# A change to a kernel

A Trainium2 kernel in raw Bass. Each change is traced through the code before it is run; then its result is given, and at the end why.

## The inputs

From the reference program:

~~~python
kernel_name = 'mk_prb_d1_jaxref_r4_0d889c'
_drawn_inputs = setup_inputs
def setup_inputs(seed: int=0):
    np.random.seed(seed)
    _w = jnp.asarray
    def _L0_attn_setup():
        import jax, jax.numpy as jnp
        import numpy as np
        B, S, E, H = (2, 512, 512, 16)
        NOPE, ROPE, VD = (128, 64, 128)
        QH = NOPE + ROPE
        LORA = 128
        ROPE_THETA = 10000.0
        EPS = 1e-06
        def _rope(xp, cos, sin):
            d2 = xp.shape[-1] // 2
            x1, x2 = (xp[..., :d2], xp[..., d2:])
            return jnp.concatenate([x1 * cos - x2 * sin, x2 * cos + x1 * sin], axis=-1)
        key = jax.random.key(seed)
        ks = jax.random.split(key, 5)
        sd = lambda n: 1.0 / np.sqrt(n)
        return {'x': jax.random.normal(ks[0], (B, S, E), jnp.float32), 'wq': jax.random.normal(ks[1], (E, H * QH), jnp.float32) * sd(E), 'wkv_a': jax.random.normal(ks[2], (E, LORA + ROPE), jnp.float32) * sd(E), 'wkv_b': jax.random.normal(ks[3], (LORA, H * (NOPE + VD)), jnp.float32) * sd(LORA), 'wo': jax.random.normal(ks[4], (H * VD, E), jnp.float32) * sd(H * VD), 'kv_norm_scale': jnp.ones((LORA,), jnp.float32)}
    _L0_attn_in = _L0_attn_setup()
    def _L0_ffn_setup():
        import math
        import jax, jax.numpy as jnp
        import numpy as np
        DIM = 512
        RANK = 8
        B, T = (4, 1024)
        def _orthogonal(key, n):
            a = jax.random.normal(key, (n, n), dtype=jnp.float32)
            q, r = jnp.linalg.qr(a)
            q = q * jnp.sign(jnp.diagonal(r))[None, :]
            return q
        key = jax.random.key(seed)
        kx, kf = jax.random.split(key)
        x = jax.random.normal(kx, (B, T, DIM), dtype=jnp.float32)
        fkeys = jax.random.split(kf, RANK)
        factors = jnp.stack([_orthogonal(fkeys[r], DIM) * (r + 1) ** (-0.5) for r in range(RANK)])
        bias = jnp.zeros((DIM,), dtype=jnp.float32)
        return {'x': x, 'factors': factors, 'bias': bias}
    _L0_ffn_in = _L0_ffn_setup()
    _d = {'L0_attn_x': _L0_attn_in['x'], 'L0_attn_wq': _L0_attn_in['wq'], 'L0_attn_wkv_a': _L0_attn_in['wkv_a'], 'L0_attn_wkv_b': _L0_attn_in['wkv_b'], 'L0_attn_wo': _L0_attn_in['wo'], 'L0_attn_kv_norm_scale': _L0_attn_in['kv_norm_scale'], 'L0_ffn_factors': _L0_ffn_in['factors'], 'L0_ffn_bias': _L0_ffn_in['bias']}
    _x0 = _d['L0_attn_x']
    _d['L0_attn_x'] = jax.random.normal(jax.random.fold_in(jax.random.key(seed), 1), (1, 2048, 512), dtype=_x0.dtype)
    del _x0
    return _d
def setup_inputs(seed=0):
    import zlib
    import numpy as np
    out = dict(_drawn_inputs(seed))
    spreads = {'L0_attn_kv_norm_scale': (1.0, 0.2), 'L0_ffn_bias': (0.0, 0.1)}
    factors = {}
    for name, (base, spread) in spreads.items():
        noise = np.random.default_rng([zlib.crc32(name.encode()), seed]).standard_normal(out[name].shape)
        drawn = base * np.exp(spread * noise) if base else spread * noise
        out[name] = jnp.asarray(drawn.astype(out[name].dtype))
    for name, factor in factors.items():
        out[name] = (out[name] * factor).astype(out[name].dtype)
    return out
~~~

## The kernel

This version passes the check below. Parts that the changes do not touch are left out, as marked.

~~~python
from contextlib import ExitStack
import numpy as np
import concourse.bass as bass
from concourse import mybir
F32, F32R = mybir.dt.float32, mybir.dt.float32r
F16, BF16 = mybir.dt.float16, mybir.dt.bfloat16
ALU = mybir.AluOpType
ACT = mybir.ActivationFunctionType
AX_X = mybir.AxisListType.X
P = 128
S, E, H = 2048, 512, 16
NOPE, ROPE, VD, LORA, RANK = 128, 64, 128, 128, 8
QH, HALF = NOPE + ROPE, ROPE // 2
CH = 512
NT, NC, KE, QT = S // P, S // CH, E // P, CH // P
NP = NT // 2
SCALE = QH ** -0.5
NEG = -1.0e30
XS, VS, KS, WS, PS, BACK = 2.0 ** 10, 2.0 ** 12, 2.0 ** 8, 2.0 ** 15, 2.0 ** 15, 2.0 ** -14
RS = XS * WS * BACK
# ... lines 21 to 26 left out
NU = NC * H
# ... lines 28 to 32 left out
SBANKS, OB, MB = 4, 4, 5
MBANKS = 3
NEX, NST = 4, 8
# ... lines 36 to 46 left out
FIRST = [sum(QT * (chunk(m) + 1) for m in range(i)) for i in range(NU + 1)]
PIECES = FIRST[NU]
# ... lines 49 to 52 left out
def rows_done(R):
    i, r = divmod(R, QT)
# ... lines 55 to 57 left out
def value_tiles(i, r):
    if not 1 <= i <= NU:
        return range(0)
    n = QT * (chunk(i - 1) + 1)
    c = chunk(i) if i < NU else 0
    cuts = (0, 0, 0, 0, n) if c == 0 else (0, 0, 0, n // 2, n) if c == 1 else (0, 0, n // 3, 2 * n // 3, n)
# ... lines 64 to 71 stand in the diff
        if i == SQUARED + 1:
            out.append(("nf", 0))
        if i and i % 2 == 0 and i + 2 < H:
            out.append(("nrm", i + 2))
    if i == NU - 1:
        out += [("out", (i - 2) * QT + t) for t in range(QT) if r == 3]
    elif 2 <= i:
        out.append(("out", (i - 2) * QT + r))
    if r == 0:
        if i % 2 and i + 2 < H:
            out.append(("tq", i + 2))
        if i // H == NC - 1 and i + 1 < NU and (i + 1) % H:
            out.append(("parts", i + 1))
# ... lines 85 to 97 stand in the diff
        if H <= i <= NU:
            out.append(("den", i - 1))
        if i // H < NC - 1 and i + 1 < NU and (i + 1) % H:
# ... lines 101 to 107 stand in the diff
            out.append(("pe", e))
    if value_tiles(i, r):
        out.append(("pv", (i - 1, value_tiles(i, r))))
# ... lines 111 to 117 stand in the diff
        if i % 2 and i + 3 < H:
            out += [("sq0", i + 3), ("sqk", i + 3)]
        if 4 <= i + 3 <= H + 2:
            out.append(("sv", i + 3))
    if r == 3:
        if 1 <= i < H:
            out.append(("den", i - 1))
        if i < H:
            out += [("sqv", i), ("sqo", i)]
        if i % 2 and i + 3 < H:
            out.append(("sq1", i + 3))
    if 1 <= i < SQUARED:
        out.append(("fac", KE + (i - 1) * QT + r))
    for n, kind in enumerate(("sqf", None, "ffh", "ffl")):
        if i == SQUARED + n and kind:
            out.append((kind, r))
    for k in range(NC):
        if i == (k * H + 1 if k else 0):
            out.append(("bias", k * QT + r))
    return out
IN_BANKS = ("q", "pe", "tkv", "wvo", "tq", "wabs", "out", "ffn")
SOON = {"nv": 0, "nf": 1, "out": 2, "tq": 3, "q": 4, "nrm": 5}
def bank_order():
    pre = []
    for t in range(NT + 4):
        if t == 0:
            pre.append(("na", 0))
        if t < NT:
# ... lines 146 to 161 stand in the diff
    ctx = ExitStack()
    with ctx:
        def sb(name, shape, dt):
            return ctx.enter_context(nc.sbuf_tensor(name, shape, dt))
# ... lines 166 to 169 left out
        vH = sb("vH", [P, NT, LORA], F16)
        vL = sb("vL", [P, NT, LORA], F16)
# ... lines 172 to 174 left out
        ex = sb("ex", [P, NEX, CH], F32)
# ... lines 176 to 186 left out
        sqs = sb("sqs", [P, E + P], BF16)
        nrm = sb("nrm", [P, 4], F32)
# ... lines 189 to 195 stand in the diff
        nv = sb("nv", [P, 2], F32)
        vtot = sb("vtot", [P, H, 6], F32)
# ... lines 198 to 202 left out
        rot = sb("rot", [P, 2, CH], F32)
# ... lines 204 to 207 left out
        nm = sb("nm", [P, 4], F32)
# ... lines 209 to 215 left out
        head = sb("head", [P, 1], F32)
        stats = sb("stats", [P, NT, 6], F32)
        mv = sb("mv", [P, NT, 2], F32)
        rstd = sb("rstd", [P, 3, NT], F32)
        ssq = sb("ssq", [P, 3, NT], F32)
        ps = ctx.enter_context(nc.psum_tensor("ps", [P, 8, CH], F32))
        q = sb("q", [P, 2, 3, CH], F16)
        with ExitStack() as stage_one:
            bias_sb = stage_one.enter_context(nc.sbuf_tensor("bias_all", [P, E], F32))
            ropen = stage_one.enter_context(nc.sbuf_tensor("ropen", [P, NT, 3, HALF], F32))
# ... lines 226 to 233 left out
        with nc.sbuf_tensor("early", [P, 2, 4, 2, KE, CH], F16) as region:
            early = [region[:, 0, 0, :, :, :], region[:, 0, 1, :, :, :], region[:, 1, 3, :, :, :]]
        pT = sb("pT", [P, 2, 2 * NT, CH], F16)
        acc_st = st[:, :, :, :, :].rearrange("p s t a n -> p (s t a n)").bitcast(F32).rearrange(
# ... lines 238 to 244 stand in the diff
        xT_d = nc.dram_tensor("x_t", [NC - 1, P, 2 * KE, CH], F16).ap()
        names = [
# ... lines 247 to 251 left out
            "v_kT", "v_ff", "v_scl", "v_na", "v_aroot", "v_froot", "v_lat", "v_nf", "v_fmax", "v_fsc", "v_nrm",
            "v_nv", "v_vroot", "v_vw", "v_vinv", "v_vsc", "v_w2", "v_rd",
            "v_fourth", "v_prod", "v_root", "v_inv", "v_tau", "v_scale", "v_tq_hi", "v_tq", "v_tkv_hi", "v_tkv", "v_wabs_hi", "v_wabs", "v_wvo_hi",
# ... lines 255 to 261 stand in the diff
        z = {n: ctx.enter_context(nc.semaphore("s_" + n)) for n in names}
        pre_uses, body_uses = bank_order()
# ... lines 264 to 272 left out
        def norm_sums(kind, n):
            if (kind, n) in use:
                return bank((kind, n))[:, 0:4]
            return ps[:, OB, {"nrm": slice(0, 4), "nv": slice(4, 6), "nf": slice(8, 12)}[kind]]
# ... lines 277 to 297 left out
        def pair(i):
            return i % H // 2
# ... lines 300 to 303 left out
        def _(e):
# ... lines 305 to 316 left out
            def outputs_bank_left():
                last = [k for k, b in zip(pre_uses, bank_of) if b == OB][-1]
                e.wait_ge(z["v_" + last[0]], count(last))
            def wq_transpose(h):
                b = free_bank(("tq", h))
                e.wait_ge(z[f"d_wq{h % 2}"], 16 * (h // 2 + 1))
                for k4 in range(KE):
                    ins = e.transpose(b[:, k4 * P:(k4 + 1) * P], wsq[:, h % 2, k4, :], ident[:, :])
                ins.then_inc(z["p_tq"], 1)
            def kv_transpose(m):
                b = free_bank(("tkv", m))
                if m < H:
                    e.wait_ge(z["g_sk"], m // 2 + 1)
                    ins = e.transpose(b[:, 0:P], wsk[:, m % 4, :], ident[:, :])
                if m >= 3:
                    e.wait_ge(z["g_sv"], m - 2)
                    ins = e.transpose(b[:, P:2 * P], wsv[:, m % 2, :], ident[:, :])
                ins.then_inc(z["p_tkv"], 1)
# ... lines 335 to 347 left out
            def w_abs(h):
                b = free_bank(("wabs", h))
                e.wait_ge(z["v_tq"], h + 1)
                e.wait_ge(z["v_tkv"], h + 1)
                for k4 in range(KE):
                    cols = slice(k4 * P, (k4 + 1) * P)
                    ins = three(b[:, cols], [wX[:, a, cols] for a in range(2)], [wKV[:, a, 0:P] for a in range(2)])
                ins.then_inc(z["p_wabs"], 1)
# ... lines 356 to 396 left out
            def q_latent(i):
                b = free_bank(("q", i))
                if i < H:
                    e.wait_ge(z["v_wabs"], i + 1)
                else:
                    e.wait_ge(z[f"d_lA{i % 2}"], 16 * ((i - H) // 2 + 1))
                    if i % H == 0:
                        e.wait_ge(z["d_xT"], 32 * (i // H))
                for k4 in range(KE):
                    ins = three(b, [wA[:, i % 2, a, k4 * P:(k4 + 1) * P] for a in range(2)],
                                [xT[:, a, k4, :] for a in range(2)], k4 == 0, k4 == KE - 1)
                ins.then_inc(z["p_q"], 1)
# ... lines 409 to 418 left out
            def scores(i, r, p):
# ... lines 420 to 425 left out
                if n == 2:
                    e.wait_ge(z["v_kva"], NP)
                    e.wait_ge(z["a_kk"], NP)
# ... lines 429 to 439 left out
            def values(i, part):
# ... lines 441 to 444 left out
                elif part.start == 0:
                    e.wait_ge(z["g_vL"], NP)
# ... lines 447 to 471 left out
            def fill(kind, n):
                if kind == "q":
                    q_latent(n)
                elif kind == "pe":
                    q_rope(n)
                elif kind == "pv":
                    values(*n)
                elif kind == "out":
                    head_output(n)
                elif kind == "wvo":
                    w_vo(n)
                elif kind == "tq":
                    wq_transpose(n)
                elif kind == "tkv":
                    kv_transpose(n)
                elif kind == "wabs":
                    w_abs(n)
                elif kind == "ffn":
                    ffn(n)
                elif kind == "nrm":
                    norm((kind, n), ("a_sqp", "a_sq0", "a_sq1", "a_r8"), nrm[:, :])
                elif kind == "nv":
                    norm((kind, n), ("a_sqv", "a_sqo"), nv[:, :])
                elif kind == "nf":
                    e.wait_ge(z["a_sqf"], KE)
                    norm((kind, n), (), nrf[:, :])
            e.wait_ge(z["g_const"], 1)
            for t in range(NT + 4):
                p = t // 2
                if t == 0:
                    norm(("na", 0), ("a_sqa",), nra[:, :])
                if t < NT:
# ... lines 504 to 521 stand in the diff
                    scores(0, 0, 1)
            for i in range(NU + 2):
                for r in range(QT):
                    if i < NU:
                        for p in range(2 if i == 0 and r == 0 else 0, chunk(i) + 1):
                            scores(i, r, p)
                    for kind, n in fills(i, r):
                        fill(kind, n)
        @block.scalar
        def _(e):
            def normalize(t):
# ... lines 533 to 535 left out
                e.activation(xn[:, t % 2, :], x_in(tile(t)), ACT.Identity, bias=rstd[:, 2, t:t + 1],
                             scale=rstd[:, 1, t:t + 1]).then_inc(z["a_xn"], 1)
            def norm_scale(p2):
                ts = slice(2 * p2, 2 * p2 + 2)
                e.wait_ge(z["v_var"], p2 + 1)
                e.activation(rstd[:, 0, ts], mv[:, ts, 1], ACT.Sqrt, bias=eps[:, 0:1],
                             scale=XS ** -2).then_inc(z["a_sd"], 1)
# ... lines 543 to 576 left out
            def squares(kind, i):
# ... lines 578 to 589 left out
                if kind == "sqk":
# ... lines 591 to 595 left out
                    e.activation(nrm[:, 3:4], rows[:, 1:2], ACT.Square).then_inc(z["a_r8"], 1)
            def factor_squares(k4):
                e.wait_ge(z["g_fac"], ADDS)
                e.wait_ge(z["a_sq"], NT)
# ... lines 600 to 602 left out
            def w_pe(i):
                e.wait_ge(z["v_tau"], i // 2 + 1)
# ... lines 605 to 607 left out
                e.activation(by4(wP[:, 0, :]), wsp[:, :, :], ACT.Identity, bias=eps[:, 2:3],
                             scale=scales[:, i // 2, 4:5]).then_inc(z["a_wpe"], 1)
            def w_o(h):
                e.wait_ge(z["d_wo"], 16 * (h + 1))
# ... lines 612 to 614 left out
                e.wait_ge(z["v_vw"], h + 1)
# ... lines 616 to 627 left out
            def q_latent(i):
                e.wait_ge(z["p_q"], i + 1)
                e.activation(q[:, i % 2, 0, :], bank(("q", i)), ACT.Copy, scale=BACK).then_inc(z["a_q"], 1)
            def rope_parts(i):
# ... lines 632 to 634 left out
                e.activation(q[:, i % 2, 2, :], rot[:, 0, :], ACT.Copy).then_inc(z["a_parts"], 1)
            def exps(i, r, p):
                n = piece(i, r, p)
                k0, keys = pieces(chunk(i), r)[p]
                if p == 0:
                    e.wait_ge(z["v_nm"], i * QT + r + 1)
# ... lines 641 to 647 left out
            def high_parts(i, r, p):
                n = piece(i, r, p)
                k0, keys = pieces(chunk(i), r)[p]
                if n >= NST:
                    e.wait_ge(*landed(n - NST))
                e.wait_ge(z["a_exp"], n + 1)
                e.activation(stage(n, keys)[:, :, 0, :], ex[:, n % NEX, 0:keys].rearrange("p (t n) -> p t n", n=P),
                             ACT.Copy).then_inc(z["a_pH"], 1)
# ... lines 656 to 660 left out
            def fill(kind, n):
                if kind == "q":
                    q_latent(n)
                elif kind == "parts":
                    rope_parts(n)
                elif kind == "pv":
                    if n[1].stop == QT * (chunk(n[0]) + 1):
                        read_output(n[0])
                elif kind == "wo":
                    w_o(n)
                elif kind == "wpe":
                    w_pe(n)
                elif kind in ("sqp", "sq0", "sq1", "sqk"):
                    squares(kind, n)
                elif kind in ("sqo", "sqv"):
                    value_squares(kind, n)
                elif kind == "sqf":
                    factor_squares(n)
                elif kind == "ffh":
                    factors_high(n)
# ... lines 681 to 687 left out
            norm_scale(0)
            e.wait_ge(z["d_wa"], 16)
            square_sum(wa_f.rearrange("p k n -> p (k n)"), 0, nra[:, :]).then_inc(z["a_sqa"], 1)
            normalize(0)
            for t in range(NT + 4):
                p = t // 2
                if t + 1 < NT:
                    normalize(t + 1)
                if t == 0:
                    e.wait_ge(z["v_lat"], 1)
                    e.activation(wa[:, 0, :, :], wa_f, ACT.Identity, bias=eps[:, 2:3], scale=lat[:, 0:1]).then_inc(
# ... lines 699 to 708 stand in the diff
                    squares("sq0", 0)
# ... lines 710 to 728 stand in the diff
                    last = chunk(i) if i < NU else -1
                    soon = last == 0 and r == 3 and i % 2
# ... lines 731 to 756 stand in the diff
                for t in range(2 * p2, 2 * p2 + 2):
                    ins = e.bn_aggr(mv[:, t, :], stats[:, t, :])
                ins.then_inc(z["v_var"], 1)
            def norm_scale(p2):
                ts = slice(2 * p2, 2 * p2 + 2)
                e.wait_ge(z["a_sd"], p2 + 1)
                e.reciprocal(rstd[:, 1, ts], rstd[:, 0, ts]).then_inc(z["v_rstd"], 1)
                e.wait_ge(z["v_rstd"], p2 + 1)
                e.scalar_tensor_tensor(out=rstd[:, 2, ts], in0=mv[:, ts, 0], scalar=-1.0, in1=rstd[:, 1, ts],
                                       op0=ALU.mult, op1=ALU.mult).then_inc(z["v_nmr"], 1)
            def root(y, n):
                return e.tensor_scalar(y.bitcast(I32), n.bitcast(I32), -0.5, ROOT, ALU.mult, ALU.add)
            def fourth_root(y, n):
                return e.tensor_scalar(y.bitcast(I32), n.bitcast(I32), 0.25, FOURTH, ALU.mult, ALU.add)
            def scale_pair(i):
                t, sc = tot[:, i // 2, :], scales[:, i // 2, :]
                b = norm_sums("nrm", i)
                e.wait_ge(z["p_nrm"], i // 2 + 1)
                e.tensor_reduce(t[:, 0:1], b[:, 0:3], AX_X, ALU.add)
                e.tensor_tensor(t[:, 1:2], b[:, 3:4], tiny[:, :], ALU.max).then_inc(z["v_nrm"], 1)
# ... lines 777 to 792 stand in the diff
                e.tensor_scalar(sc[:, 3:4], t[:, 6:7], -c, None, ALU.mult).then_inc(z["v_scale"], 1)
            def scale_value(h):
                t, sc = vtot[:, h, :], vsc[:, h, :]
# ... lines 796 to 798 left out
                if h == SQUARED:
                    e.wait_ge(z["p_nf"], 1)
# ... lines 801 to 810 stand in the diff
                e.wait_ge(z["p_na"], 1)
                e.tensor_tensor(lat[:, 0:1], bank(("na", 0))[:, 0:1], tiny[:, :], ALU.max).then_inc(z["v_na"], 1)
                e.wait_ge(z["v_na"], 1)
                e.tensor_scalar(lat[:, 4:5], lat[:, 0:1], (KS / RS) ** 2, None, ALU.mult)
                root(lat[:, 3:4], lat[:, 0:1]).then_inc(z["v_aroot"], 1)
                e.wait_ge(z["v_aroot"], 1)
                e.tensor_scalar(lat[:, 0:1], lat[:, 3:4], WS, None, ALU.mult)
# ... lines 818 to 823 stand in the diff
                e.wait_ge(z["v_nf"], 1)
                e.tensor_tensor(fsc[:, 1:2], fsc[:, 4:5], tiny[:, :], ALU.max).then_inc(z["v_fmax"], 1)
                e.wait_ge(z["v_fmax"], 1)
                root(fsc[:, 0:1], fsc[:, 1:2]).then_inc(z["v_froot"], 1)
                e.wait_ge(z["v_froot"], 1)
                e.tensor_scalar(fsc[:, 3:4], fsc[:, 0:1], WS * XS * float(RANK) ** 0.5, None, ALU.mult)
                e.tensor_scalar(fsc[:, 1:2], fsc[:, 0:1], WS, None, ALU.mult).then_inc(z["v_fsc"], 1)
# ... lines 831 to 836 left out
            def wq_transpose(h):
                b = bank(("tq", h))
                e.wait_ge(z["p_tq"], h + 1)
                if h:
                    e.wait_ge(z["p_wabs"], h)
                e.wait_ge(z["v_w2"], h // 2 + 1)
                size = scales[:, h // 2, 0:1]
                e.tensor_scalar(wX[:, 0, :], b, size, None, ALU.mult).then_inc(z["v_tq_hi"], 1)
                e.wait_ge(z["v_tq_hi"], h + 1)
                e.scalar_tensor_tensor(out=wX[:, 1, :], in0=b, scalar=size, in1=wX[:, 0, :], op0=ALU.mult,
                                       op1=ALU.subtract).then_inc(z["v_tq"], 1)
            def kv_transpose(m):
                b = bank(("tkv", m))
                parts = []
                if m < H:
                    e.wait_ge(z["v_w2"], m // 2 + 1)
                    parts.append((slice(0, P), scales[:, m // 2, 1:2]))
                if m >= 3:
                    e.wait_ge(z["v_vw"], m - 2)
# ... lines 856 to 869 left out
            def w_abs(h):
                b = bank(("wabs", h))
                e.wait_ge(z["p_wabs"], h + 1)
                if h >= 2:
                    e.wait_ge(z[f"d_sA{h % 2}"], 16 * (h // 2))
                e.tensor_scalar(wA[:, h % 2, 0, :], b, 1.0 / WS, None, ALU.mult).then_inc(z["v_wabs_hi"], 1)
                e.wait_ge(z["v_wabs_hi"], h + 1)
                e.scalar_tensor_tensor(out=wA[:, h % 2, 1, :], in0=b, scalar=1.0 / WS, in1=wA[:, h % 2, 0, :],
                                       op0=ALU.mult, op1=ALU.subtract).then_inc(z["v_wabs"], 1)
# ... lines 879 to 882 left out
            def w_vo(h):
                b = bank(("wvo", h))
                e.wait_ge(z["p_wvo"], h + 1)
                e.tensor_scalar(wV[:, h % 2, 0, :], b, 1.0 / WS, None, ALU.mult).then_inc(z["v_wvo_hi"], 1)
# ... lines 887 to 921 left out
            def ffn(n):
# ... lines 923 to 925 left out
                e.scalar_tensor_tensor(out=a, in0=bank(("ffn", n)), scalar=fsc[:, 2:3], in1=a, op0=ALU.mult,
                                       op1=ALU.add).then_inc(z["v_ffn"], 1)
            def q_latent(i):
                e.wait_ge(z["a_q"], i + 1)
                e.scalar_tensor_tensor(out=q[:, i % 2, 1, :], in0=bank(("q", i)), scalar=BACK, in1=q[:, i % 2, 0, :],
                                       op0=ALU.mult, op1=ALU.subtract).then_inc(z["v_q"], 1)
            def q_rope(i):
                b = bank(("pe", i))
                if i % H == 0:
                    e.wait_ge(z["d_tab"], 16 * (i // H + 1))
# ... lines 936 to 940 left out
                e.tensor_tensor(rot[ROPE:P, 1, :], b[0:ROPE, :], tab[ROPE:P, 1, :], ALU.mult).then_inc(z["v_pe"], 1)
            def maxima(i, r, p):
# ... lines 943 to 946 left out
                R = i * QT + r
                m = gm[:, R % 4, p:p + 1]
# ... lines 949 to 951 left out
                else:
                    e.tensor_tensor_reduce(out=b, in0=b, in1=cmask[:, CH - keys:CH], scale=1.0, scalar=NEG,
                                           op0=ALU.add, op1=ALU.max, accum_out=m).then_inc(z["v_max"], 1)
            def row_max(i, r):
                c = chunk(i)
                R = i * QT + r
                m = gm[:, R % 4, 0:1]
                e.wait_ge(z["v_max"], piece(i, r, c) + 1)
                if c:
                    m = rm[:, R % 4:R % 4 + 1]
                    e.tensor_reduce(m, gm[:, R % 4, 0:c + 1], AX_X, ALU.max).then_inc(z["v_rm"], 1)
                    e.wait_ge(z["v_rm"], min(R + 1, QT * H * (NC - 1)))
                if R >= 4:
# ... lines 965 to 972 stand in the diff
                e.wait_ge(z["a_exp"], FIRST[i + 1])
                e.tensor_reduce(tsum[:, i % 2, :], s, AX_X, ALU.add).then_inc(z["v_ts"], 1)
# ... lines 975 to 979 left out
                e.scalar_tensor_tensor(out=rden[:, i % 2, :], in0=rtmp[:, i % 2, :], scalar=1.0 / (WS * shrink(c)),
# ... lines 981 to 986 left out
            def head_output(n):
# ... lines 988 to 998 left out
                e.scalar_tensor_tensor(out=a, in0=bank(("out", n)), scalar=rden[:, i % 2, t:t + 1], in1=a,
                                       op0=ALU.mult, op1=ALU.add).then_inc(z["v_out"], 1)
            def fill(kind, n):
# ... lines 1002 to 1031 left out
            norm_stats(0)
            norm_scale(0)
            scale_latent()
            norm_stats(1)
            e.wait_ge(z["a_wa"], 1)
            e.scalar_tensor_tensor(out=wa[:, 1, :, :], in0=wa_f, scalar=lat[:, 0:1], in1=wa[:, 0, :, :],
                                   op0=ALU.mult, op1=ALU.subtract).then_inc(z["v_wa"], 1)
            for t in range(NT + 4):
                p = t // 2
                if t % 2 == 0 and 0 <= p - 2 < NP - 1:
# ... lines 1042 to 1073 stand in the diff
                        for p in range(chunk(i) + 1):
                            maxima(i, r, p)
# ... lines 1076 to 1083 stand in the diff
                k4, n = i % KE, i - KE
                if n == 0:
                    e.wait_ge(z["d_w"], 16 * KE)
# ... lines 1087 to 1089 left out
                e.tensor_tensor(fsum[:, k4, :], fsum[:, k4, :], fland[:, n % 2, :], ALU.add).then_inc(z["g_fac"], 1)
            def value_parts(p2):
                ts, values = both(p2), kt[p2 % 4][:, :, 0:LORA]
                e.wait_ge(z["a_kk"], p2 + 1)
                e.tensor_copy(vH[:, ts, :], values).then_inc(z["g_vH"], 1)
                e.wait_ge(z["g_vH"], p2 + 1)
                e.tensor_tensor(vL[:, ts, :], values, vH[:, ts, :], ALU.subtract).then_inc(z["g_vL"], 1)
            def turned_keys(p2):
                turned = kt[p2 % 4][:, :, P:2 * P].rearrange("p t (a d n) -> p t a d n", a=2, d=2)
                e.wait_ge(z["v_kva"], p2 + 1)
                for d in (1, 0):
                    ins = e.tensor_tensor(turned[:, :, :, d, :], turned[:, :, :, 0, :], ktmp[:, p2 % 4, :, :, :],
                                          ALU.add)
                ins.then_inc(z["g_kk"], 1)
            def add_bias(n):
                a = residual(FFN[n])
                if n == 0:
                    e.wait_ge(z["d_bias"], 16)
                    e.wait_ge(z["a_xn"], NT)
# ... lines 1109 to 1112 left out
                e.tensor_tensor(a, a, biasb if n < QT else wso[:, :], ALU.add).then_inc(z["g_bias"], 1)
            def scale_keys(i):
                e.wait_ge(z["d_scl"], 16)
                for n in range(2):
                    e.wait_ge(z[f"d_wk{i % 4 + n}"], 16 * (i // 4 + 1))
                w = wsk[:, i % 4:i % 4 + 2, :].rearrange("p a n -> p (a n)")
                e.tensor_tensor(w, w, scl[:, 0:1].broadcast_to([P, 2 * P]), ALU.mult).then_inc(z["g_sk"], 1)
            def scale_values(m):
                e.wait_ge(z["v_scl"], 1)
                e.wait_ge(z[f"d_wv{m % 2}"], 16 * ((m - 1) // 2))
                e.tensor_tensor(wsv[:, m % 2, :], wsv[:, m % 2, :], scl[:, 1:2].broadcast_to([P, P]), ALU.mult).then_inc(
                    z["g_sv"], 1)
            def q_rope(i):
                e.wait_ge(z["v_pe"], i // 2 + 1)
                e.tensor_tensor(rot[:, 0, :], rot[:, 0, :], rot[:, 1, :], ALU.add).then_inc(z["g_rot"], 1)
            def rope_parts(i):
                e.wait_ge(z["a_parts"], i + 1)
                if i == 0:
                    e.wait_ge(z["g_rot"], 1)
                    e.wait_ge(z["g_kk"], NP - 1)
# ... lines 1133 to 1136 left out
                for half in range(2):
                    src = slice((2 * half + i % 2) * HALF, (2 * half + i % 2 + 1) * HALF)
                    dst = slice((2 * half + 1 - i % 2) * HALF, (2 * half + 2 - i % 2) * HALF)
                    e.tensor_tensor(hi[dst, :], rot[src, 0, :], hi[src, :], ALU.subtract).then_inc(
                        z["g_parts"], 1)
                    e.wait_ge(z["g_parts"], 2 * i + half + 1)
            def low_parts(i, r, p):
# ... lines 1144 to 1147 left out
                e.tensor_tensor(s[:, :, 1, :], ex[:, n % NEX, 0:keys].rearrange("p (t n) -> p t n", n=P),
# ... lines 1149 to 1153 left out
            e.memset(head[:, :], HEADROOM)
            e.memset(cmask[:, :], 0.0)
            e.memset(ident[:, :], 0.0).then_inc(z["g_zero"], 1)
            e.wait_ge(z["g_zero"], 1)
            e.affine_select(out=ident[:, :], in_=ident[:, :], compare_op=ALU.not_equal, fill=1.0, base=0,
                            pattern=[[-1, P]], channel_multiplier=1)
# ... lines 1160 to 1174 stand in the diff
                        for p in range(chunk(i) + 1):
                            low_parts(i, r, p)
                    for kind, n in fills(i, r):
                        if kind == "sk":
                            scale_keys(n)
                        elif kind == "sv":
                            scale_values(n)
                        elif kind == "pe":
                            q_rope(n)
                        elif kind == "parts":
# ... lines 1185 to 1190 left out
        def _(e):
            wqv = wq.rearrange("(k p) n -> p k n", p=P)
            def load_x(p2):
                if p2 >= 2:
                    e.wait_ge(z[f"d_x{p2 % 2}"], 16 * (p2 // 2))
                n = PAIRS[p2]
# ... lines 1197 to 1202 stand in the diff
                if h >= 2:
                    e.wait_ge(z["p_tq"], h - 1)
                    e.wait_ge(z[f"a_sq{h % 2}"], h // 2)
                e.dma_start(wsq[:, h % 2, :, :], wqv[:, :, h * QH:h * QH + NOPE]).then_inc(z[f"d_wq{h % 2}"], 16)
            def load_wk(m):
                if m >= 4:
                    e.wait_ge(z["p_tkv"], m - 3)
                    e.wait_ge(z["a_sqk"], (m - 4) // 2 + 1)
                e.dma_start(wsk[:, m % 4, :], wkv_b[:, m * 2 * P:m * 2 * P + P]).then_inc(z[f"d_wk{m % 4}"], 16)
# ... lines 1212 to 1216 left out
            def load_wo(h):
                if h:
                    e.wait_ge(z["v_wo"], h)
                e.dma_start(wso[:, :], wo[h * VD:(h + 1) * VD, :]).then_inc(z["d_wo"], 16)
            def load_wp(i):
                if i:
                    e.wait_ge(z["v_wpe"], i // 2)
                for half in range(2):
                    for b in range(2):
                        at, src = (2 * half + b) * HALF, (i + b) * QH + NOPE + half * HALF
                        e.dma_start(wsp[:, :, at:at + HALF], wqv[:, :, src:src + HALF]).then_inc(z["d_wp"], 16)
            def load_factor(i):
                r, k4 = divmod(i, KE)
                src = factors[r, k4 * P:(k4 + 1) * P, :]
                if i == 0:
                    e.wait_ge(z["p_kT"], NP)
                    e.wait_ge(z["g_vL"], NP)
                if r == 0:
                    e.dma_start(fsum[:, k4, :], src).then_inc(z["d_w"], 16)
# ... lines 1236 to 1240 left out
            def load_table(c):
                e.dma_start(tab[:, :, :], rope_t[:, :, c * CH:(c + 1) * CH]).then_inc(z["d_tab"], 16)
            def store_abs(h):
                e.wait_ge(z["v_wabs"], h + 1)
                e.dma_start(wA_d[h], wA[:, h % 2, :, :]).then_inc(z[f"d_sA{h % 2}"], 16)
# ... lines 1246 to 1261 left out
            def load_pe(i):
                if i == H:
                    e.wait_ge(z["d_sP"], 16 * (H // 2))
                e.wait_ge(z["p_pe"], i // 2)
                e.dma_start(wP[:, :, :], wP_d[i % H // 2]).then_inc(z["d_lP"], 16)
# ... lines 1267 to 1277 left out
            def load_bias(dst, sem):
                e.dma_start(dst, bias.rearrange("(a n) -> a n", a=1).broadcast_to([P, E])).then_inc(z[sem], 16)
            def store_chunk(c):
                e.wait_ge(z["v_xt"], QT * (c + 2))
                e.dma_start(xT_d[c], early[c].rearrange("p a k n -> p (a k) n")).then_inc(z["d_xTs"], 16)
# ... lines 1283 to 1299 left out
            e.dma_start(wa_f, wkv_a.rearrange("(k p) n -> p k n", p=P)).then_inc(z["d_wa"], 16)
            load_x(1)
            e.dma_start(scl[:, 0:1], kvs.rearrange("(p a) -> p a", a=1)).then_inc(z["d_scl"], 16)
            load_x(2)
            for m in range(2):
                load_wk(m)
                load_wq(m)
# ... lines 1307 to 1309 left out
            for p in range(4, NP):
                load_x(p)
            load_wk(2)
            load_wk(3)
            load_wv(3)
            load_bias(biasb, "d_bias")
            load_table(ORDER[0])
            load_wo(0)
            load_wk(4)
            for c in range(NC - 1):
                store_chunk(c)
            for m in range(2, 4):
# ... lines 1322 to 1332 stand in the diff
                    if r == 0:
                        if 4 <= i + 3 <= H + 2:
# ... lines 1335 to 1340 stand in the diff
                        load_abs(i + 3)
                    if r == 3 and 1 <= i <= H:
# ... lines 1343 to 1347 left out
                    if i == 0 and r >= 2:
                        for n in range(KE):
                            if r == 2 or n < 2:
# ... lines 1351 to 1365 stand in the diff
                    if r == 0 and h == H - 2 and k + 1 < NC:
                        load_chunk(k + 1)
# ... lines 1368 to 1374 left out
            e.wait_ge(z["d_out"], 16 * NT)
# ... lines 1376 to 1405 left out
~~~

## The check

Each version is built for the chip and then run in the instruction-level simulator with its race detector on. The run must end, and the outputs must be finite and agree with the reference within bounds. A version can fail by a data race, a semaphore race, a deadlock, NaN or inf, wrong values, a read of memory that it has not written, or a refusal by the build. The simulator fills memory that was never written with NaN and refuses most reads of bytes that still belong to an earlier tile.

## Change 1, to the kernel above

~~~diff
--- before.py
+++ after.py
@@ -64,8 +64,11 @@
     return range(cuts[r], cuts[r + 1])
 def fills(i, r):
     out = []
+    if i == 0:
+        out += [[("tq", 1), ("tkv", 1), ("sq1", 2)], [("wabs", 1), ("nrm", 2), ("wpe", 2)],
+                [("q", 1), ("tq", 2), ("tkv", 2), ("wpe_low", 2)], [("wabs", 2)]][r]
     if r == 0:
-        if i < NU - 1:
+        if 1 <= i < NU - 1:
             out.append(("q", i + 1))
         if 1 <= i <= H:
             out.append(("nv", i - 1))
@@ -85,13 +88,9 @@
     if i in FFN_UNITS:
         out.append(("ffn", FFN_UNITS.index(i) * QT + r))
     if r == 1:
-        if i == 0:
-            out.append(("nrm", 2))
-        if i % 2 == 0 and i + 2 < H:
-            out.append(("wpe", i + 2))
-        if i % 2 == 0 and i + 2 < H:
-            out.append(("tq", i + 2))
-        if i + 2 <= H + 2:
+        if i and i % 2 == 0 and i + 2 < H:
+            out += [("wpe", i + 2), ("tq", i + 2)]
+        if i and i + 2 <= H + 2:
             out.append(("tkv", i + 2))
         if 1 <= i <= H:
             out += [("wo", i - 1), ("wo_low", i - 1)]
@@ -101,7 +100,7 @@
             out.append(("parts", i + 1))
         if i % 2 and i + 3 < H:
             out += [("sk", i + 3), ("sqp", i + 3)]
-    if r == 2 and i % 2 == 0 and i + 2 < H:
+    if r == 2 and i and i % 2 == 0 and i + 2 < H:
         out.append(("wpe_low", i + 2))
     for e in range(2, NU, 2):
         if (i, r) == pe_at(e):
@@ -111,7 +110,7 @@
     if r == 2:
         if 1 <= i <= H:
             out.append(("wvo", i - 1))
-        if i + 2 < H:
+        if i and i + 2 < H:
             out.append(("wabs", i + 2))
         if i + 1 < NU and (i + 1) % H == 0:
             out.append(("parts", i + 1))
@@ -146,16 +145,14 @@
             pre.append(("xt", t))
         if t == 7:
             pre.append(("nrm", 0))
-        if t in (8, 11):
-            pre += [("tq", t // 3 - 2), ("tkv", t // 3 - 2)]
-        if t in (10, 13):
-            pre.append(("wabs", t // 3 - 3))
+        if t == 9:
+            pre += [("tq", 0), ("tkv", 0)]
+        if t == 11:
+            pre.append(("wabs", 0))
         if t % 2 == 1 and 0 <= t // 2 - 2 < NP:
             pre.append(("kT", t // 2 - 2))
-        if t == NT - 2:
-            pre.append(("pe", 0))
-        if t == NT - 1:
-            pre.append(("q", 0))
+        if t == 13:
+            pre += [("pe", 0), ("q", 0)]
     body = [k for i in range(NU + 2) for r in range(QT) for k in fills(i, r) if k[0] in IN_BANKS]
     return pre, body
 def build(nc, x, wq, wkv_a, wkv_b, wo, kvs, factors, bias, rope_t, rope_n, out):
@@ -189,7 +186,7 @@
         rows = sb("rows", [P, 2], F32)
         nra = sb("nra", [P, 1], F32)
         nrf = sb("nrf", [P, KE], F32)
-        lat = sb("lat", [P, 5], F32)
+        lat = sb("lat", [P, 6], F32)
         fsc = sb("fsc", [P, 5], F32)
         tot = sb("tot", [P, H // 2, 8], F32)
         scales = sb("scales", [P, H // 2, 5], F32)
@@ -238,7 +235,7 @@
             "p (c t n) -> p c t n", c=2, t=QT)
         wa_f = vH[:, :, :].rearrange("p t n -> p (t n)").bitcast(F32)[:, 0:KE * QH].rearrange(
             "p (k n) -> p k n", k=KE)
-        xn = rot
+        xn = ex
         wA_d = nc.dram_tensor("w_abs", [H, P, 2, E], F16).ap()
         wV_d = nc.dram_tensor("w_vo", [H, P, 2, E], F16).ap()
         wP_d = nc.dram_tensor("w_pe", [H // 2, P, 2, E], F16).ap()
@@ -255,7 +252,7 @@
             "v_wvo", "v_wpe", "v_wo", "v_q", "v_pe",
             "v_rm", "v_nm", "v_ffn", "v_ts", "v_den", "v_o", "v_out", "v_max",
             "g_zero", "g_const", "g_sk", "g_sv", "g_fac", "g_bias", "g_rot", "g_parts", "g_pL", "g_kk", "g_vH", "g_vL",
-            "d_wq0", "d_wq1", "d_wo", "d_wp", "d_wk0", "d_wk1", "d_wk2", "d_wk3", "d_wv0", "d_wv1", "d_scl", "d_tab", "d_x0", "d_x1", "d_w", "d_wa", "d_bias",
+            "d_wq0", "d_wq1", "d_wo", "d_wp", "d_wk0", "d_wk1", "d_wk2", "d_wk3", "d_wv0", "d_wv1", "d_scl", "d_tab", "d_x0", "d_xb", "d_x1", "d_w", "d_wa", "d_bias",
             "d_ropen", "d_f0", "d_f1", "d_xTs", "d_bias2", "d_acc", "d_xT", "d_out",
             "d_sA0", "d_sA1", "d_sV0", "d_sV1", "d_sP", "d_lA0", "d_lA1", "d_lV0", "d_lV1", "d_lP"]
         names += [f"d_pT{n}" for n in range(NST)]
@@ -504,18 +501,17 @@
                     transpose_x(t)
                 if t == 7:
                     norm(("nrm", 0), ("a_sqp", "a_sq0", "a_sq1", "a_r8"), nrm[:, :])
-                if t in (8, 11):
-                    wq_transpose(t // 3 - 2)
-                    kv_transpose(t // 3 - 2)
-                if t in (10, 13):
-                    w_abs(t // 3 - 3)
+                if t == 9:
+                    wq_transpose(0)
+                    kv_transpose(0)
+                if t == 11:
+                    w_abs(0)
                 if 0 <= t - 2 < NT:
                     latent_product(t - 2)
                 if t % 2 == 1 and 0 <= p - 2 < NP:
                     keys(p - 2)
-                if t == NT - 2:
+                if t == 13:
                     q_rope(0)
-                if t == NT - 1:
                     q_latent(0)
                 if t == NT + 2:
                     scores(0, 0, 0)
@@ -699,10 +695,10 @@
                         z["a_wa"], 1)
                 if t < NT:
                     transpose_x(t)
-                if t == 0:
-                    norm_scale(1)
                 if t % 2 == 0 and 0 <= p - 2 < NP:
                     latent_scale(p - 2)
+                if t % 2 == 0 and p + 1 < NP:
+                    norm_scale(p + 1)
                 if t == 3:
                     e.wait_ge(z["a_sqa"], 1)
                     squares("sqk", 0)
@@ -710,19 +706,17 @@
                 if t == 5:
                     squares("sq1", 0)
                     squares("sqp", 0)
-                if t == 12:
+                if t == 10:
                     w_pe(0)
-                if t == NT:
+                if t == 14:
                     q_latent(0)
                 if t % 2 == 1 and 0 <= p - 1 < NP:
                     latent(p - 1)
-                if t == NT + 1:
+                if t == NT:
                     rope_parts(0)
                 if t % 2 == 1 and 0 <= p - 2 < NP:
                     keys(p - 2)
-                if t % 2 == 1 and p + 2 < NP:
-                    norm_scale(p + 2)
-            for kind in ("sqk", "sqp", "sq0", "sq1"):
+            for kind in ("sqk", "sqp", "sq0"):
                 squares(kind, 2)
             for i in range(NU + 2):
                 for r in range(QT):
@@ -731,26 +725,29 @@
                     for kind, n in fills(i, r):
                         if soon and kind == "pv":
                             fill(kind, n)
+                    early = ("q", "wo", "parts", "sqv") + (("sq1",) if i == 0 else ())
                     for p in range(last + 1):
                         exps(i, r, p)
-                        if p:
+                        if p and i:
                             high_parts(i, r, p - 1)
-                        if p == 2 and r < 2:
+                        if p == (2 if i else 3) and (r < 2 or i == 0):
                             for kind, n in fills(i, r):
-                                if kind in ("q", "wo", "parts", "sqv"):
+                                if kind in early:
                                     fill(kind, n)
-                    if last >= 0:
-                        high_parts(i, r, last)
+                    for p in range(0 if i == 0 else max(last, 0), last + 1):
+                        high_parts(i, r, p)
                     for kind, n in fills(i, r):
                         if soon and kind == "pv":
                             continue
-                        if last < 2 or r >= 2 or kind not in ("q", "wo", "parts", "sqv"):
+                        if last < 2 or (r >= 2 and i) or kind not in early:
                             fill(kind, n)
         @block.vector
         def _(e):
             def norm_stats(p2):
                 e.wait_ge(z[f"d_x{p2 % 2}"], 16 * (p2 // 2 + 1))
                 for t in range(2 * p2, 2 * p2 + 2):
+                    if t == 1:
+                        e.wait_ge(z["d_xb"], 16)
                     ins = e.bn_stats(stats[:, t, :], x_in(tile(t)))
                 ins.then_inc(z["v_bn"], 1)
                 e.wait_ge(z["v_bn"], p2 + 1)
@@ -777,16 +774,17 @@
                 e.wait_ge(z["v_nrm"], i // 2 + 1)
                 fourth_root(t[:, 2:3], t[:, 1:2]).then_inc(z["v_fourth"], 1)
                 e.wait_ge(z["v_fourth"], i // 2 + 1)
-                e.tensor_tensor(t[:, 1:2], t[:, 2:3], lat[:, 4:5], ALU.add).then_inc(z["v_prod"], 1)
+                e.tensor_scalar(t[:, 1:2], t[:, 2:3], lat[:, 4:5], None, ALU.add).then_inc(z["v_prod"], 1)
+                root(t[:, 3:4], t[:, 0:1])
                 e.wait_ge(z["v_prod"], i // 2 + 1)
-                root(t[:, 3:5], t[:, 0:2]).then_inc(z["v_root"], 1)
+                root(t[:, 4:5], t[:, 1:2]).then_inc(z["v_root"], 1)
                 e.wait_ge(z["v_root"], i // 2 + 1)
-                e.tensor_tensor(t[:, 5:6], t[:, 3:4], t[:, 4:5], ALU.mult)
-                e.tensor_scalar(sc[:, 0:2], t[:, 3:5], WS, None, ALU.mult).then_inc(z["v_w2"], 1)
+                e.tensor_scalar(t[:, 5:6], t[:, 3:4], t[:, 4:5], None, ALU.mult)
+                e.tensor_scalar(sc[:, 0:1], t[:, 3:4], WS, None, ALU.mult)
+                e.tensor_scalar(sc[:, 1:2], t[:, 4:5], WS, None, ALU.mult).then_inc(z["v_w2"], 1)
                 e.wait_ge(z["v_w2"], i // 2 + 1)
                 e.reciprocal(t[:, 6:7], t[:, 5:6]).then_inc(z["v_inv"], 1)
-                e.scalar_tensor_tensor(out=sc[:, 4:5], in0=t[:, 5:6], scalar=WS * KS / RS, in1=lat[:, 2:3],
-                                       op0=ALU.mult, op1=ALU.mult).then_inc(z["v_tau"], 1)
+                e.tensor_scalar(sc[:, 4:5], t[:, 5:6], lat[:, 5:6], None, ALU.mult).then_inc(z["v_tau"], 1)
                 e.wait_ge(z["v_inv"], i // 2 + 1)
                 c = SCALE / (WS * XS * BACK * KS)
                 e.tensor_scalar(sc[:, 2:3], t[:, 6:7], c, None, ALU.mult)
@@ -801,10 +799,12 @@
                 e.tensor_tensor(t[:, 0:2], norm_sums("nv", h), tiny[:, :].broadcast_to([P, 2]), ALU.max).then_inc(
                     z["v_nv"], 1)
                 e.wait_ge(z["v_nv"], h + 1)
-                root(t[:, 2:4], t[:, 0:2]).then_inc(z["v_vroot"], 1)
+                root(t[:, 2:3], t[:, 0:1])
+                root(t[:, 3:4], t[:, 1:2]).then_inc(z["v_vroot"], 1)
                 e.wait_ge(z["v_vroot"], h + 1)
-                e.tensor_tensor(t[:, 4:5], t[:, 2:3], t[:, 3:4], ALU.mult)
-                e.tensor_scalar(sc[:, 0:2], t[:, 2:4], WS, None, ALU.mult).then_inc(z["v_vw"], 1)
+                e.tensor_scalar(t[:, 4:5], t[:, 2:3], t[:, 3:4], None, ALU.mult)
+                e.tensor_scalar(sc[:, 0:1], t[:, 2:3], WS, None, ALU.mult)
+                e.tensor_scalar(sc[:, 1:2], t[:, 3:4], WS, None, ALU.mult).then_inc(z["v_vw"], 1)
                 e.wait_ge(z["v_vw"], h + 1)
                 e.reciprocal(sc[:, 2:3], t[:, 4:5]).then_inc(z["v_vsc"], 1)
             def scale_latent():
@@ -818,6 +818,8 @@
                 e.scalar_tensor_tensor(out=lat[:, 1:2], in0=lat[:, 3:4], scalar=1e-6 * (WS * XS / VS) ** 2,
                                        in1=lat[:, 3:4], op0=ALU.mult, op1=ALU.mult)
                 e.reciprocal(lat[:, 2:3], lat[:, 3:4]).then_inc(z["v_lat"], 1)
+                e.wait_ge(z["v_lat"], 1)
+                e.tensor_scalar(lat[:, 5:6], lat[:, 2:3], WS * KS / RS, None, ALU.mult).then_inc(z["v_lat"], 1)
             def scale_factors():
                 e.wait_ge(z["p_nf"], 1)
                 e.tensor_reduce(fsc[:, 4:5], norm_sums("nf", 0), AX_X, ALU.add).then_inc(z["v_nf"], 1)
@@ -965,8 +967,8 @@
                     e.wait_ge(z["a_exp"], rows_done(R - 4))
                 if i < H and r == 0:
                     e.wait_ge(z["v_scale"], i // 2 + 1)
-                e.scalar_tensor_tensor(out=nm[:, R % 4:R % 4 + 1], in0=m, scalar=scales[:, pair(i), 3:4], in1=head[:, 0:1],
-                                       op0=ALU.mult, op1=ALU.add).then_inc(z["v_nm"], 1)
+                e.tensor_scalar(nm[:, R % 4:R % 4 + 1], m, scales[:, pair(i), 3:4], head[:, 0:1], ALU.mult,
+                                ALU.add).then_inc(z["v_nm"], 1)
             def denominators(i):
                 c = chunk(i)
                 s = ssum[:, i % 2, :, 0:c + 1]
@@ -1042,32 +1044,28 @@
                     latent(p - 2)
                 if t < NT:
                     transpose_x(t)
-                if t == 0:
-                    norm_scale(1)
                 if t == 4:
                     e.wait_ge(z["d_scl"], 16)
                     e.tensor_scalar(scl[:, 1:2], scl[:, 0:1], 1.0 / VS, None, ALU.mult).then_inc(z["v_scl"], 1)
-                if t == 7:
+                if t == 8:
                     scale_pair(0)
-                if t in (8, 11):
-                    wq_transpose(t // 3 - 2)
-                    kv_transpose(t // 3 - 2)
-                if t in (10, 13):
-                    w_abs(t // 3 - 3)
-                if t == 13:
+                if t == 10:
+                    wq_transpose(0)
+                    kv_transpose(0)
+                if t == 12:
+                    w_abs(0)
                     w_pe(0)
-                if t == NT - 1:
+                if t == 14:
                     q_rope(0)
+                    q_latent(0)
                 if t == NT + 1:
-                    q_latent(0)
                     latent(NP - 1)
+                if t % 2 == 0 and p + 1 < NP:
+                    norm_scale(p + 1)
                 if t % 2 == 1 and 0 <= p - 2 < NP:
                     keys(p - 2)
-                if p + 2 < NP:
-                    if t % 2 == 0:
-                        norm_stats(p + 2)
-                    else:
-                        norm_scale(p + 2)
+                if t % 2 == 1 and p + 2 < NP:
+                    norm_stats(p + 2)
             for i in range(NU + 2):
                 for r in range(QT):
                     if i < NU:
@@ -1076,8 +1074,11 @@
                         row_max(i, r)
                     if r == 0 and 2 <= i:
                         read_output(i - 2)
+                    if (i, r) == (0, 3):
+                        q_latent(1)
                     for kind, n in sorted(fills(i, r), key=lambda work: SOON.get(work[0], len(SOON)) if 1 <= i < H else 0):
-                        fill(kind, n)
+                        if (kind, n) != ("q", 1):
+                            fill(kind, n)
         @block.gpsimd
         def _(e):
             def factor(i):
@@ -1160,15 +1161,20 @@
             e.affine_select(out=cmask[:, :], in_=cmask[:, :], compare_op=ALU.is_ge, fill=NEG, base=CH - P,
                             pattern=[[-1, CH]], channel_multiplier=1).then_inc(z["g_const"], 1)
             scale_keys(0)
-            scale_keys(2)
-            scale_values(3)
             for p2 in range(NP):
                 turned_keys(p2)
                 if p2 == NP - 2:
                     rope_parts(0)
-                value_parts(p2)
+                if p2 < NP - 2:
+                    value_parts(p2)
+                if p2 == 1:
+                    scale_keys(2)
+                if p2 == 2:
+                    scale_values(3)
                 if p2 == NP - 3:
                     q_rope(0)
+            value_parts(NP - 2)
+            value_parts(NP - 1)
             for i in range(NU + 1):
                 for r in range(QT):
                     if i < NU:
@@ -1197,6 +1203,10 @@
                 t = 2 * n % QT
                 c = 2 * n // QT
                 dst = (acc[:, ORDER.index(c), t:t + 2, :] if c in ORDER[:2] else acc_st[:, c, t:t + 2, :])
+                if p2 == 0:
+                    e.dma_start(dst[:, 0, :], x[2 * n * P:(2 * n + 1) * P, :]).then_inc(z["d_x0"], 16)
+                    e.dma_start(dst[:, 1, :], x[(2 * n + 1) * P:(2 * n + 2) * P, :]).then_inc(z["d_xb"], 16)
+                    return
                 e.dma_start(dst, x[2 * n * P:(2 * n + 2) * P, :].rearrange("(t p) n -> p t n", p=P)).then_inc(
                     z[f"d_x{p2 % 2}"], 16)
             def load_wq(h):
@@ -1322,11 +1332,17 @@
                 load_wq(m)
             load_wp(2)
             store_abs(0)
-            store_abs(1)
             store_pe(0)
             for i in range(NU + 2):
                 k, h = divmod(i, H)
                 for r in range(QT):
+                    if r == 2:
+                        if 1 <= i < H:
+                            load_wo(i)
+                        if i + 5 < H:
+                            load_wk(i + 5)
+                        if i + 4 < H:
+                            load_wq(i + 4)
                     if i < NU:
                         for p in range(chunk(i) + 1):
                             transpose(i, r, p)
@@ -1335,6 +1351,9 @@
                             load_wv(i + 3)
                         if 1 <= i and i + 1 < H:
                             store_abs(i + 1)
+                    if (i, r) == (0, 2):
+                        store_abs(1)
+                    if r == 0:
                         if H <= i - 1 < NU:
                             load_vo(i - 1)
                     if r == 1 and H <= i + 3 < NU:
@@ -1351,15 +1370,8 @@
                                 load_factor((r - 2) * KE + n)
                     if 1 <= i and KE + (i - 1) * QT + r + 2 < NF:
                         load_factor(KE + (i - 1) * QT + r + 2)
-                    if r == 2:
-                        if 1 <= i < H:
-                            load_wo(i)
-                        if i + 5 < H:
-                            load_wk(i + 5)
-                        if i + 4 < H:
-                            load_wq(i + 4)
-                        if i % 2 and H <= i + 3 < NU:
-                            load_pe(i + 3)
+                    if r == 2 and i % 2 and H <= i + 3 < NU:
+                        load_pe(i + 3)
                     if r == 1 and h == H - 3 and k + 1 < NC:
                         e.wait_ge(z["v_pe"], (k + 1) * H // 2)
                         load_table(ORDER[k + 1])
~~~

### Trace

1. The diff in order.
- `fills`: unit 0 gets its own list; head 1's `tq`/`tkv`/`wabs` move out of the prologue.
- `bank_order` and the PE prologue: `tq0`/`tkv0` at t=9, `wabs0` at 11, `pe0`/`q0` at 13.
- `lat` grows to 6 columns; `xn` aliases `ex`, not `rot`; semaphore `d_xb` is new.
- Scalar: `norm_scale` at even t, `w_pe(0)` at 10, `q_latent(0)` at 14, `rope_parts(0)` at 16; `sq1` of pair 2 goes to unit 0; in each row of unit 0 `high_parts` follow all exps of that row.
- Vector: `d_xb` wait, per-column roots, `tensor_scalar` forms, second `v_lat` increment, prologue shifts, `q_latent(1)` at (0,3).
- GpSimd: `scale_keys(2)`, `scale_values(3)` and the last two `value_parts` move.
- Sync: pair 0 load split; the r==2 loads `load_wo`, `load_wk` and `load_wq` go before `transpose`; `store_abs(1)` goes to (0,2).

2. Split load. Does each byte of pair 0 have a waited increment? `dst[:, 0, :]` raises `d_x0` to 16 and `dst[:, 1, :]` raises `d_xb` to 16. `norm_stats(0)` waits `d_x0` 16, reads tile 0, then waits `d_xb` 16 before tile 1. `load_x(2)` still waits `d_x0` 16 and pair 2 brings it to 32, so the counts hold. Scalar reads tile 1 only with `rstd`, which Vector makes after both waits.

3. `xn = ex`. `ex` is `[P, 4, CH]` F32 and `xn[:, t % 2, :]` uses slots 0 and 1. Can `exps(0,0,0)` overwrite a tile PE still reads? It waits `v_nm` 1, which needs `maxima` of `scores(0,0,*)`. PE issues those after every `transpose_x`, and the TensorE page of the Trainium skill states that matmuls complete in program order. The overlap is closed, and `rot` is free for `q_rope(0)` at t=14.

4. Scalars. `lat[:, 5:6]` is written after `wait_ge(z["v_lat"], 1)` and takes `v_lat` to 2. Scalar waits only for 1, to read column 0, so the first increment serves it. Column 5 is read in `scale_pair` with no wait for 2. Vector meanwhile waits `v_bn` 2 in `norm_stats(1)`, raised by a later Vector instruction on the FIFO queue, so column 5 is written by then. `t[:, 3:4]` is rooted from `t[:, 0:1]` after `v_nrm`; `v_root` comes on the second root. `sc[:, 0:1]` precedes the `v_w2` increment. The pointer operands are all fp32 `[P, 1]`, `head` and `scales` in one instruction included, which the VectorE page allows with a shared dtype. The arithmetic is the same as before.

5. Norm pipeline. Scalar t=0 does `norm_scale(1)`, needing `v_var` 2 from `norm_stats(1)` before Vector's loop. Vector t=1 does `norm_stats(2)`; scalar and Vector t=2 do `norm_scale(2)`; scalar t=3 normalizes tile 4. The last is `norm_scale(7)` at t=12, ahead of tile 14 at scalar t=13. Stats 2..7 run at odd t 1..11. No gap.

6. Prologue banks. Four banks hold them if OB joins the three MB banks, as `outputs_bank_left` indicates; the allocation lines are left out. Order from t=9: xt9, tq0, tkv0, kT2, xt10, xt11, wabs0, kT3, xt12, xt13, kT4, pe0, q0, xt14, xt15, kT5. Does the one-iteration lag of Vector deadlock? xt11 waits for tq0, evacuated at Vector t=10 after xt10 only. wabs0 waits for tkv0, same t. kT4 waits for wabs0, evacuated at t=12 after xt12, which needs only xt10. xt15 waits for kT4 at t=13. kT5 waits for pe0 at t=14, after xt14. Every wait points backward.

7. `q_rope(0)` on PE at t=13 needs the `w_pe` parts. Scalar makes its part at t=10 after `v_tau` 1 (Vector t=8), Vector its part at t=12. `q_latent(0)` needs `v_wabs` 1, at t=12. Scalar `rope_parts(0)` at t=16 needs GpSimd's `q_rope(0)`, which follows `value_parts(5)` and so `a_kk` 6, scalar t=14. The later `value_parts(6)` and `(7)` touch `kt` slots 2 and 3, which no later pair refills; PE still waits `g_vL` NP.

8. Start of the body: is there a cycle through Sync? Scalar runs `squares("sqp", 2)` before any exp. That load, `load_wp(2)`, sits behind `load_wq(3)`, which waits `p_tq` 2, and head 1's `tq` is now in (0,0). PE reaches it after pieces 0..3 of `scores`, which fill four score banks and need keys, `v_q` 1 and `parts`, all prologue work, but no exp. `tq1` needs only `d_wq1` 16 and a prologue bank. So `p_tq` becomes 2, `load_wq(3)` and `load_wp(2)` go out, and the scalar engine proceeds. This suspicion closes.

9. Unit 0 by r. (0,0): scalar `sq1` of pair 2 waits for head 3's load, just released. (0,1): `wabs1` has `v_tq` 2 and `v_tkv` 2; `nrm2` has all squares; `w_pe(2)` gets `v_tau` 2. (0,2): `q1` has `v_wabs` 2; `tq2` has `v_w2` 2. (0,3): `wabs2`. With three banks, `wabs2` reuses `q1`'s bank, freed by Vector's `q_latent(1)` at (0,3), placed before the fills; its `a_q` 2 comes from scalar (0,2). `("q", 1)` is skipped at (0,2), so it runs once.

10. Unit 0 exps. Chunk 0 is last, by `min(R + 1, QT * H * (NC - 1))`, and piece 2 of the first row needs all NP key pairs, so chunk(0) is 3 and p==3 exists. Four exps fill the four `ex` slots; `high_parts` 0..3 follow; exps of n=4 come after them on the same queue. Early kinds run once, by `(r >= 2 and i)`. The local name `early` shadows the list of regions in the scalar block; whether a left-out scalar helper names it directly cannot be read.

11. Sync at (0,2): `load_wk(5)` needs `p_tkv` 2; `load_wq(4)` needs `p_tq` 3 and `a_sq0` 2. PE reaches `tq2` with `a_exp` 8, from scalar (0,1), and `high_parts` there write `st` slots 4..7 for the first time. So no `transpose(0,2,*)` is needed. For i=2, `load_wq(6)` needs `p_tq` 5, given at (2,1). `load_wo(i)` needs `v_wo` i, from (i,1). `store_abs(1)` gives `d_sA1` 16 before `w_abs(3)` at (1,2).

12. Weighing. Each new wait has a producer earlier on its own chain, and the moved writes keep an ordered reader. The riskiest access is the `load_wq(3)` wait ahead of `load_wp(2)`, closed by PE's `tq1` needing no exp. The left-out bank allocation and the shadowed name leave some doubt. The forecast is that the version passes.

Verdict before the run: it passes the check (chance of passing: 77 in 100).

### Result

The version passed the check. It also gave the right result on a Trainium2 chip.

## Why change 1 passed

A near version failed with a data race:

~~~text
RaceCondition: Single-core race (core 0)
WRITE(rot) without proper synchronization with prior op READ(rot) which is PE instruction #280, but this WRITE is only synchronized with PE instructions through #267.
Prior Instruction I-425 :  PE Matmult wait:S[s_a_xn]>=16 out=[dt.float32@ps_set+2048:[[4096, 128], [1, 128]]] in=[dt.float32@ident_set:[[128, 128], [1, 128]], dt.float32@rot_set+512:[[1024, 128], [1, 128]]] start_tensor_calc=True stop_tensor_calc=True is_transpose=True tile_size=(128, 128) tile_position=(0, 0) 
[cut]
~~~

From that version to this one:

~~~diff
--- before.py
+++ after.py
@@ -236,5 +236,5 @@
         wa_f = vH[:, :, :].rearrange("p t n -> p (t n)").bitcast(F32)[:, 0:KE * QH].rearrange(
             "p (k n) -> p k n", k=KE)
-        xn = rot
+        xn = ex
         wA_d = nc.dram_tensor("w_abs", [H, P, 2, E], F16).ap()
         wV_d = nc.dram_tensor("w_vo", [H, P, 2, E], F16).ap()
@@ -1166,5 +1166,5 @@
                 if p2 == NP - 2:
                     rope_parts(0)
-                else:
+                if p2 < NP - 2:
                     value_parts(p2)
                 if p2 == 1:
~~~

The easiest break is the buffer behind `xn`. The change moves Vector's `q_rope(0)`, which writes `rot`, from t=15 to t=14. PE still has to transpose tile 15 out of `xn[:, t % 2, :]`, slot 1.

The near version kept `xn = rot` and failed there. The reader in its message waits `s_a_xn` >= 16, which is tile 15, and reads `rot_set+512`, slot 1 of `rot`. The message does not name the writer; it is likely Vector's `q_rope(0)`, whose ordering reaches PE #267 while that transpose is #280.

In the kernel before the change, `q_rope(0)` stood at `t == NT - 1`, behind Vector's own `transpose_x(15)`, so tile 15 had likely been read (that helper's waits are left out).

`xn = ex` removes the clash. The next writer of `ex` is `exps(0,0,0)`, which waits `v_nm` 1. That comes through maxima of scores that PE issues after every transpose, and the Trainium skill's TensorE page says matmuls complete in order.

The other differing line was not reported. With `else:`, `value_parts(7)` would run in the loop after only parts 0 to 5, take `g_vH` to 7 and wait for 8, a hang by the code (not run alone). `if p2 < NP - 2:` prevents it.

The trace in hindsight. The forecast was right. Step 3 decided it: `ex` is rewritten only after a chain through scores that follow all transposes, and `rot` is thereby free at t=14. Step 3 rested on the waits of `maxima`, which are left out; step 6 on the left-out bank allocation; step 7 on left-out waits of the scalar helpers; step 10 left open whether a hidden helper uses the shadowed `early`. The pass settles for the simulator that neither the banks nor the shadowed name breaks the run, and the separate chip result was right as well. Step 7 placed `value_parts(6)` and `(7)` after the loop without counting `g_vH`, which reaches 8 in order.

To carry over. When a change moves an engine's first write to a buffer earlier in a prologue, list every alias of that buffer and check that the last read under the other name is ordered before the new write. Recount same-engine semaphore waits when loop trips are split off.
